# Finer expert-weight chunks loaded inside the expert loop, a fourth prefetched row pair, and a later wait for the last residual store

A Trainium2 kernel in raw Bass, reviewed for correctness before it was run.

## The reference

~~~python
import numpy as np
import jax
import jax.numpy as jnp
def _softmax(x, axis=-1):
    return jax.nn.softmax(x, axis=axis)
def _gelu(x):
    return jax.nn.gelu(x, approximate=True)
def _silu(x):
    return jax.nn.silu(x)
def _sigmoid(x):
    return jax.nn.sigmoid(x)
def _layernorm(x, axis=-1, eps=1e-05):
    m = jnp.mean(x, axis=axis, keepdims=True)
    v = jnp.var(x, axis=axis, keepdims=True)
    return (x - m) / jnp.sqrt(v + eps)
def _scatter_add(tgt, idx, src, axis=0):
    return tgt.at[idx].add(src)
def _segment_sum(src, seg, n):
    return jax.ops.segment_sum(src, seg, n)
kernel_name = 'mk_prb_d1_jaxref_r8_5e9536'
def setup_inputs(seed: int=0):
    np.random.seed(seed)
    _w = jnp.asarray
    def _L0_attn_setup():
        import jax, jax.numpy as jnp
        import numpy as np
        H = 256
        NH = 16
        NOPE = 128
        ROPE = 64
        VD = 128
        QR = 128
        KVR = 64
        ROPE_BASE = 10000.0
        EPS = 1e-06
        def rmsnorm(x, scale):
            var = jnp.mean(jnp.square(x), axis=-1, keepdims=True)
            return x * jax.lax.rsqrt(var + EPS) * scale
        def rope_cos_sin(seq_len, dim, offset=0):
            half = dim // 2
            inv_freq = 1.0 / ROPE_BASE ** (jnp.arange(half, dtype=jnp.float32) * 2.0 / dim)
            pos = jnp.arange(offset, offset + seq_len, dtype=jnp.float32)
            ang = pos[:, None] * inv_freq[None, :]
            return (jnp.cos(ang), jnp.sin(ang))
        def apply_rope_single(x, cos, sin):
            x1 = x[..., ::2]
            x2 = x[..., 1::2]
            c = cos[None, None, :, :]
            s = sin[None, None, :, :]
            rotated = jnp.stack([x1 * c - x2 * s, x1 * s + x2 * c], axis=-1)
            return rotated.reshape(x.shape)
        key = jax.random.key(seed)
        ks = jax.random.split(key, 12)
        B, S = (2, 256)
        w = lambda k, shp: jax.random.normal(k, shp, dtype=jnp.float32) * 0.02
        return {'x': jax.random.normal(ks[0], (B, S, H), dtype=jnp.float32), 'W_cq': w(ks[1], (H, QR)), 'q_scale': jnp.ones((QR,), dtype=jnp.float32), 'W_dq_nope': w(ks[2], (QR, NH * NOPE)), 'W_dq_rope': w(ks[3], (QR, NH * ROPE)), 'W_ckv': w(ks[4], (H, KVR)), 'kv_scale': jnp.ones((KVR,), dtype=jnp.float32), 'W_dk_nope': w(ks[5], (KVR, NH * NOPE)), 'W_dv': w(ks[6], (KVR, NH * VD)), 'W_krope': w(ks[7], (H, ROPE)), 'W_o': w(ks[8], (NH * VD, H))}
    _L0_attn_in = _L0_attn_setup()
    def _L0_ffn_setup():
        import jax, jax.numpy as jnp
        import numpy as np
        HID = 256
        N_EXP = 32
        F_EXP = 96
        TOP_K = 6
        F_SH = 192
        B, S = (1, 128)
        key = jax.random.key(seed)
        ks = jax.random.split(key, 8)
        s = 0.02
        return {'hidden_states': jax.random.normal(ks[0], (B, S, HID), dtype=jnp.float32), 'gate_w': jax.random.normal(ks[1], (HID, N_EXP), dtype=jnp.float32) * s, 'wg': jax.random.normal(ks[2], (N_EXP, HID, F_EXP), dtype=jnp.float32) * s, 'wu': jax.random.normal(ks[3], (N_EXP, HID, F_EXP), dtype=jnp.float32) * s, 'wd': jax.random.normal(ks[4], (N_EXP, F_EXP, HID), dtype=jnp.float32) * s, 'sg': jax.random.normal(ks[5], (HID, F_SH), dtype=jnp.float32) * s, 'su': jax.random.normal(ks[6], (HID, F_SH), dtype=jnp.float32) * s, 'sd': jax.random.normal(ks[7], (F_SH, HID), dtype=jnp.float32) * s}
    _L0_ffn_in = _L0_ffn_setup()
    _d = {'L0_attn_x': _L0_attn_in['x'], 'L0_attn_W_cq': _L0_attn_in['W_cq'], 'L0_attn_q_scale': _L0_attn_in['q_scale'], 'L0_attn_W_dq_nope': _L0_attn_in['W_dq_nope'], 'L0_attn_W_dq_rope': _L0_attn_in['W_dq_rope'], 'L0_attn_W_ckv': _L0_attn_in['W_ckv'], 'L0_attn_kv_scale': _L0_attn_in['kv_scale'], 'L0_attn_W_dk_nope': _L0_attn_in['W_dk_nope'], 'L0_attn_W_dv': _L0_attn_in['W_dv'], 'L0_attn_W_krope': _L0_attn_in['W_krope'], 'L0_attn_W_o': _L0_attn_in['W_o'], 'L0_ffn_gate_w': _L0_ffn_in['gate_w'], 'L0_ffn_wg': _L0_ffn_in['wg'], 'L0_ffn_wu': _L0_ffn_in['wu'], 'L0_ffn_wd': _L0_ffn_in['wd'], 'L0_ffn_sg': _L0_ffn_in['sg'], 'L0_ffn_su': _L0_ffn_in['su'], 'L0_ffn_sd': _L0_ffn_in['sd']}
    _x0 = _d['L0_attn_x']
    _d['L0_attn_x'] = jax.random.normal(jax.random.fold_in(jax.random.key(seed), 1), (8, 512, 256), dtype=_x0.dtype)
    del _x0
    return _d
def reference(L0_attn_x, L0_attn_W_cq, L0_attn_q_scale, L0_attn_W_dq_nope, L0_attn_W_dq_rope, L0_attn_W_ckv, L0_attn_kv_scale, L0_attn_W_dk_nope, L0_attn_W_dv, L0_attn_W_krope, L0_attn_W_o, L0_ffn_gate_w, L0_ffn_wg, L0_ffn_wu, L0_ffn_wd, L0_ffn_sg, L0_ffn_su, L0_ffn_sd):
    def _L0_attn_ref(x, W_cq, q_scale, W_dq_nope, W_dq_rope, W_ckv, kv_scale, W_dk_nope, W_dv, W_krope, W_o):
        import jax, jax.numpy as jnp
        import numpy as np
        H = 256
        NH = 16
        NOPE = 128
        ROPE = 64
        VD = 128
        QR = 128
        KVR = 64
        ROPE_BASE = 10000.0
        EPS = 1e-06
        def rmsnorm(x, scale):
            var = jnp.mean(jnp.square(x), axis=-1, keepdims=True)
            return x * jax.lax.rsqrt(var + EPS) * scale
        def rope_cos_sin(seq_len, dim, offset=0):
            half = dim // 2
            inv_freq = 1.0 / ROPE_BASE ** (jnp.arange(half, dtype=jnp.float32) * 2.0 / dim)
            pos = jnp.arange(offset, offset + seq_len, dtype=jnp.float32)
            ang = pos[:, None] * inv_freq[None, :]
            return (jnp.cos(ang), jnp.sin(ang))
        def apply_rope_single(x, cos, sin):
            x1 = x[..., ::2]
            x2 = x[..., 1::2]
            c = cos[None, None, :, :]
            s = sin[None, None, :, :]
            rotated = jnp.stack([x1 * c - x2 * s, x1 * s + x2 * c], axis=-1)
            return rotated.reshape(x.shape)
        B, S, _ = x.shape
        norm_q = rmsnorm(x @ W_cq, q_scale)
        q_nope = (norm_q @ W_dq_nope).reshape(B, S, NH, NOPE)
        q_rope = (norm_q @ W_dq_rope).reshape(B, S, NH, ROPE)
        norm_kv = rmsnorm(x @ W_ckv, kv_scale)
        k_nope = (norm_kv @ W_dk_nope).reshape(B, S, NH, NOPE)
        value = (norm_kv @ W_dv).reshape(B, S, NH, VD)
        k_rope = (x @ W_krope).reshape(B, S, 1, ROPE)
        q_nope = q_nope.transpose(0, 2, 1, 3)
        q_rope = q_rope.transpose(0, 2, 1, 3)
        k_nope = k_nope.transpose(0, 2, 1, 3)
        k_rope = k_rope.transpose(0, 2, 1, 3)
        value = value.transpose(0, 2, 1, 3)
        cos, sin = rope_cos_sin(S, ROPE, offset=0)
        q_rope = apply_rope_single(q_rope, cos, sin)
        k_rope = apply_rope_single(k_rope, cos, sin) / NH
        full_head_dim = NOPE + ROPE
        query = jnp.concatenate([q_nope, q_rope], axis=-1)
        key = jnp.concatenate([k_nope, jnp.broadcast_to(k_rope, k_nope.shape[:-1] + (ROPE,))], axis=-1)
        scale = 1.0 / jnp.sqrt(jnp.asarray(full_head_dim, dtype=x.dtype))
        scores = jnp.einsum('bhqd,bhkd->bhqk', query, key) * scale
        causal = jnp.tril(jnp.ones((S, S), dtype=jnp.bool_))
        scores = jnp.where(causal[None, None, :, :], scores, -1000000000.0)
        attn = jax.nn.softmax(scores, axis=-1)
        out = jnp.einsum('bhqk,bhkd->bhqd', attn, value)
        out = out.transpose(0, 2, 1, 3).reshape(B, S, NH * VD)
        return out @ W_o
    def _L0_ffn_ref(hidden_states, gate_w, wg, wu, wd, sg, su, sd):
        import jax, jax.numpy as jnp
        import numpy as np
        HID = 256
        N_EXP = 32
        F_EXP = 96
        TOP_K = 6
        F_SH = 192
        B, S = (1, 128)
        orig_shape = hidden_states.shape
        x = hidden_states.reshape(-1, HID)
        scores = jax.nn.sigmoid(x @ gate_w)
        topk_w, topk_i = jax.lax.top_k(scores, TOP_K)
        topk_w = topk_w / (jnp.sum(topk_w, axis=-1, keepdims=True) + 1e-20)
        combine = jnp.sum(jax.nn.one_hot(topk_i, N_EXP, dtype=topk_w.dtype) * topk_w[..., None], axis=1)
        g = jnp.einsum('td,edf->tef', x, wg)
        u = jnp.einsum('td,edf->tef', x, wu)
        act = jax.nn.silu(g) * u
        routed = jnp.einsum('tef,efd,te->td', act, wd, combine)
        routed = routed.reshape(orig_shape)
        shared = jax.nn.silu(hidden_states @ sg) * (hidden_states @ su) @ sd
        return routed + shared
    x = L0_attn_x
    xn = _layernorm(x, axis=-1)
    x = x + _L0_attn_ref(xn, L0_attn_W_cq, L0_attn_q_scale, L0_attn_W_dq_nope, L0_attn_W_dq_rope, L0_attn_W_ckv, L0_attn_kv_scale, L0_attn_W_dk_nope, L0_attn_W_dv, L0_attn_W_krope, L0_attn_W_o) + _L0_ffn_ref(xn, L0_ffn_gate_w, L0_ffn_wg, L0_ffn_wu, L0_ffn_wd, L0_ffn_sg, L0_ffn_su, L0_ffn_sd)
    return x
_drawn_inputs = setup_inputs
def setup_inputs(seed=0):
    import zlib
    import numpy as np
    out = dict(_drawn_inputs(seed))
    spreads = {'L0_attn_q_scale': (1.0, 0.6), 'L0_attn_kv_scale': (1.0, 0.6)}
    factors = {'L0_attn_W_cq': 8.0,
     'L0_attn_W_dq_nope': 8.0,
     'L0_attn_W_dq_rope': 8.0,
     'L0_attn_W_ckv': 3.257,
     'L0_attn_W_dk_nope': 8.0,
     'L0_attn_W_dv': 3.246,
     'L0_attn_W_krope': 8.0,
     'L0_attn_W_o': 3.366,
     'L0_ffn_gate_w': 8.0,
     'L0_ffn_wg': 8.0,
     'L0_ffn_wu': 8.0,
     'L0_ffn_wd': 8.0,
     'L0_ffn_sg': 3.926,
     'L0_ffn_su': 3.863,
     'L0_ffn_sd': 3.862}
    for name, (base, spread) in spreads.items():
        noise = np.random.default_rng([zlib.crc32(name.encode()), seed]).standard_normal(out[name].shape)
        drawn = base * np.exp(spread * noise) if base else spread * noise
        out[name] = jnp.asarray(drawn.astype(out[name].dtype))
    for name, factor in factors.items():
        out[name] = (out[name] * factor).astype(out[name].dtype)
    return out
~~~

## The kernel before

This version passed the check below.

Parts that the change does not touch are left out, as marked.

~~~python
from contextlib import ExitStack
import concourse.bass as bass
from concourse import mybir
F32 = mybir.dt.float32
F32R = mybir.dt.float32r
BF16 = mybir.dt.bfloat16
I32 = mybir.dt.int32
U8 = mybir.dt.uint8
ALU = mybir.AluOpType
ACT = mybir.ActivationFunctionType
AX = mybir.AxisListType
P = 128
B, S, H = 8, 512, 256
TT = S // P
KC = H // P
NH, NOPE, ROPE, VD = 16, 128, 64, 128
HALF = ROPE // 2
QR, KVR = 128, 64
NP_ = NH // 2
NE, FE, FSH, TOPK = 32, 96, 192, 6
HALFK = TOPK // 2
SC = -(-FSH // P)
NT = B * TT
HB = B // 2
GT = NT // 2
NTILE = NT * TOPK + NE
NSTEP = NT
GATHERED = [*range(GT, NT), *range(GT)]
PACE = 2
ZCOLS = 2048
ZFILLS = NTILE // 16
CW = QR + KVR + ROPE + NE
CKV, CKR, CG = QR, QR + KVR, QR + KVR + ROPE
SCALE = float((NOPE + ROPE) ** -0.5)
LN_EPS, RMS_EPS = 1e-5, 1e-6
MASKED = -1e30
PT_AT = [0, 512, 1024, 896]
PT_W = 1280
Q_ORDER = [3, 2, 1, 0]
SWAP = [(i + 16) % 32 for i in range(32)]
# ... lines 41 to 51 left out
def build(nc, x, wc, wqr, nopeT, dkT, dvT, wo, qscale, kvscale, rope, route_row, tile_no, wgu, wd, sgu, sd, out):
    with ExitStack() as top:
        def sem(name):
            return top.enter_context(nc.semaphore(name))
        def dram(name, shape, dt=F32):
            return nc.dram_tensor(name, shape, dt, kind="Internal").ap()
# ... lines 58 to 64 left out
        wvo_dram = dram("wvo_dram", (2, P, NP_, H))
        sorted_x = dram("sorted_x", (NTILE * P, H))
        sorted_y = dram("sorted_y", (NTILE * P, H))
        tile_expert = dram("tile_expert", (2, P), U8)
        def sb(name, shape, dt=F32):
            return top.enter_context(nc.sbuf_tensor(name, shape, dt))
# ... lines 71 to 77 left out
        done = HeadsDone(sem)
        weights = ExpertWeights(nc, top, sem)
        owner_stored = sem("owner_stored")
        ps = top.enter_context(nc.psum_tensor("ps", [P, 8, 512], F32))
        with ExitStack() as ctx:
            attention(nc, ctx, sem, x, wc, wqr, nopeT, dkT, dvT, wo, qscale, kvscale, rope, route_row, tile_no, sgu, sd,
                      xn_dram, base_dram, nqt_dram, nkv_dram, kt_dram, wq_dram, wvo_dram, rope_dram, sorted_x, tile_expert,
                      comb, slot_of, slot_top, slot_no, ident, owner, owner_stored, mask, done, ps, weights, wgu, wd)
        with ExitStack() as ctx:
            last = LastHeads(nc, ctx, sem)
            experts(nc, sem, last, rope_dram, nqt_dram, kt_dram, nkv_dram, wq_dram, wvo_dram, done,
                    wgu, wd, sorted_x, sorted_y, tile_expert, base_dram,
                    comb, slot_of, slot_top, slot_no, ident, owner_stored, ps, out, weights)
            heads_last(nc, ctx, sem, last, mask, nqt_dram, nkv_dram, base_dram, sorted_y,
                       slot_no, ident, done, ps, out, weights)
def attention(nc, ctx, sem, x, wc, wqr, nopeT, dkT, dvT, wo, qscale, kvscale, rope, route_row, tile_no, sgu, sd,
              xn_dram, base_dram, nqt_dram, nkv_dram, kt_dram, wq_dram, wvo_dram, rope_dram, sorted_x, tile_expert,
              comb, slot_of, slot_top, slot_no, ident, owner, owner_stored, mask, done, ps, weights, wgu, wd):
    def sb(name, shape, dt=F32):
        return ctx.enter_context(nc.sbuf_tensor(name, shape, dt))
# ... lines 98 to 108 left out
    wc_sb = latents(nc.sbuf_tensor("wc_sb", [P, KC, CW], F32))
    sgu_sb = latents(nc.sbuf_tensor("sgu_sb", [P, KC, 3, P], F32))
    sd_sb = latents(nc.sbuf_tensor("sd_sb", [P, SC, H], F32))
    XBUF = 3
    x_in = [latents(nc.sbuf_tensor(f"x_in{i}", [P, TT, H], F32)) for i in range(XBUF)]
    x_t = x.rearrange("b (t p) h -> b p t h", p=P)
    x_loaded = [sem(f"x_loaded{i}") for i in range(XBUF)]
    kvs_bc = latents(nc.sbuf_tensor("kvs_bc", [P, KVR], F32))
    rope_sb = latents(nc.sbuf_tensor("rope_sb", [P, 2, TT, 2, ROPE], F32))
    route_c = latents(nc.sbuf_tensor("route_c", [P, NSTEP + NE * NE], F32))
    tile_c = latents(nc.sbuf_tensor("tile_c", [P, 1], F32))
    earlier = latents(nc.sbuf_tensor("earlier", [P, P], BF16))
    every = latents(nc.sbuf_tensor("every", [P, P], BF16))
# ... lines 122 to 130 left out
    EARLY = 4
    zero_part = sorted_x.rearrange("(i p n) h -> i p (n h)", i=ZFILLS, p=P).rearrange("i p (a f) -> i p a f", f=ZCOLS)
    with ExitStack() as pctx:
        room_a, room_b, room_c = weights.rooms()
        wo_raw = room_a.sb("wo_raw", [P, NH, H])
        nope_raw = room_b.sb("nope_raw", [P, NH, QR])
# ... lines 137 to 141 left out
        qs = pctx.enter_context(nc.sbuf_tensor("qs", [P, 1], F32))
# ... lines 143 to 145 left out
        with nc.Block() as block:
            @block.sync
            def _(sp):
# ... lines 149 to 166 left out
                sp.wait_ge(zeros_made, 1)
                for i in range(EARLY):
                    sp.dma_start(zero_part[i], zeros[:].unsqueeze(1).to_broadcast([P, zero_part.shape[2], ZCOLS]))\
                        .then_inc(zeros_stored, 16)
# ... lines 171 to 237 left out
    with lctx:
        project(nc, lctx, sem, x_t, x_in, x_loaded, XBUF, wc_sb, sgu_sb, sd_sb, kvs_bc, kt_s, rope_sb, minus_half, ident, comb, ps,
                xn_dram, base_dram, nqt_dram, nkv_dram, kt_dram, tile_expert, zeros, zero_part, zeros_stored, EARLY,
                route_c, tile_c, earlier, every, slot_of, slot_top, slot_no, owner, owner_stored, nqt, nkv, x_res, done, weights)
    heads_first(nc, ctx, sem, nqt, nkv, x_res, wq_s, wvo_s, kt_s, rope_t, ident, mask, ps,
                nqt_dram, nkv_dram, wq_dram, wvo_dram, rope_dram, base_dram, xn_dram, sorted_x, slot_no, zeros, zero_part, zeros_stored, EARLY, done,
                weights, wgu, wd, tile_expert, owner_stored)
def project(nc, ctx, sem, x_t, x_in, x_loaded, XBUF, wc_sb, sgu_sb, sd_sb, kvs_bc, kt_s, rope_sb, minus_half, ident, comb, ps,
            xn_dram, base_dram, nqt_dram, nkv_dram, kt_dram, tile_expert, zeros, zero_part, zeros_stored, EARLY,
            route_c, tile_c, earlier, every, slot_of, slot_top, slot_no, owner, owner_stored, f_nqt, f_nkv, x_res, done, weights):
    def sb(name, shape, dt=F32):
        return ctx.enter_context(nc.sbuf_tensor(name, shape, dt))
    room_a, room_b, room_c = weights.rooms()
    spare = sb("spare", [P, 8])
    stats = sb("stats", [P, TT, 6])
# ... lines 253 to 259 left out
    PARTS = [slice(0, P), slice(FSH - P, P)]
    NONE = slice(0, FSH - P)
# ... lines 262 to 318 left out
    OWNER_STEP = 7
    GATE_CHAIN = 8
# ... lines 321 to 325 left out
    with nc.Block() as block:
        @block.sync
        def _(sp):
# ... lines 329 to 342 left out
            def body(i, j):
# ... lines 344 to 346 left out
                if j is not None:
                    store_tokens(j)
                if EARLY + i < ZFILLS:
                    sp.dma_start(zero_part[EARLY + i], zeros[:].unsqueeze(1).to_broadcast([P, zero_part.shape[2], ZCOLS]))\
                        .then_inc(zeros_stored, 16)
                if i > 0 and i + XBUF - 1 < B:
# ... lines 353 to 652 left out
                chain(dve.tensor_reduce(tiles_used[:], filled[:], AX.X, ALU.add))
                chain(dve.tensor_scalar(tiles_of[:], tiles_used[:], 1.0, None, ALU.max))
                no_later = route_c[:, NSTEP:].rearrange("p (e f) -> p e f", f=NE)
                chain(dve.tensor_tensor(upto[:], tiles_of[:].unsqueeze(1).to_broadcast([P, NE, NE]), no_later, ALU.mult))
                chain(dve.tensor_reduce(ends[:], upto[:], AX.X, ALU.add))
                dve.tensor_scalar(passed[:, 0, :], ends[:], tile_c[:, 0:1], None, ALU.is_le)
                chain(dve.tensor_scalar(passed[:, 1, :], ends[:], tile_c2[:, 0:1], None, ALU.is_le))
                chain(dve.tensor_reduce(owner_f[:], passed[:], AX.X, ALU.add))
                assert steps[0] == OWNER_STEP, steps[0]
                chain(dve.tensor_tensor(starts[:], ends[:], tiles_of[:], ALU.subtract))
                chain(dve.tensor_scalar(first_row[:, 0, :], starts[:], float(P), 1.0, ALU.mult, ALU.add))
                chain(dve.tensor_tensor(first_row[:, 1, :], count_ps[:, 0, :], first_row[:, 0, :], ALU.add))
                dve.wait_ge(ranked, 1)
                for g in range(2):
                    ins = dve.tensor_tensor(sum_row[:, g * GT:(g + 1) * GT, :], rank_ps[:, g],
                                            first_row[:, g, :].unsqueeze(1).to_broadcast([P, GT, NE]), ALU.add)
                chain(ins)
                chain(dve.tensor_tensor(slot_of[:], sum_row[:], mask[:], ALU.mult))
                dve.wait_ge(owner_turned, 1)
                dve.tensor_scalar(owner[:], owner_ps, float(NE - 1), None, ALU.min).then_inc(owner_ready, 1)
                for t in range(NT):
                    ins = dve.max(slot_top[:, t, :], slot_of[:, t, :])
                chain(ins)
                dve.tensor_scalar(slot_no[:], slot_top[:, :, 0:TOPK], -1.0, None, ALU.add)
            start()
            body(0, 1, None)
            for i in range(1, B - 1):
                body(i, i + 1, i - 1)
            body(B - 1, None, B - 2)
            add_shared(B - 1, 3)
            gates_pick(B - 1)
            gates_share(B - 1)
            routes()
class Room:
    def __init__(self, nc, start, size):
        self.nc, self.at, self.end = nc, start, start + size
    def sb(self, name, shape, dt=F32):
        size = 4
        for n in shape[1:]:
            size *= n
        assert self.at + size <= self.end, name
        tensor = self.nc.alloc_sbuf_tensor_at(name, shape, dt, offset=self.at)
        self.at += size
        return tensor
class ExpertWeights:
    CHUNKS = 4
    EACH = NE // CHUNKS
    UP, DOWN = 4 * NE * 2 * FE, 4 * NE * H
    AHEAD = 4
    def __init__(self, nc, ctx, sem):
        size = KC * self.UP + self.DOWN
        ctx.enter_context(nc.sbuf_tensor("expert_region", [P, size // 4], F32))
        self.nc, self.size = nc, size
        self.start = nc.sbuf_base - size
        whole = Room(nc, self.start, size)
        self.wgu = [whole.sb(f"wgu_sb{kc}", [P, NE, 2 * FE]) for kc in range(KC)]
        self.wd = whole.sb("wd_sb", [FE, NE, H])
        self.rows_in = [ctx.enter_context(nc.sbuf_tensor(f"rows_in{i}", [P, 2, H], F32)) for i in range(self.AHEAD)]
        self.expert_row = ctx.enter_context(nc.sbuf_tensor("expert_row", [1, 2 * P], U8))
        self.chunk_loaded = [sem(f"chunk_loaded{i}") for i in range(self.CHUNKS)]
        self.in_loaded = [sem(f"in_loaded{i}") for i in range(self.AHEAD)]
        self.expert_loaded = sem("expert_loaded")
    def whole(self):
        return Room(self.nc, self.start, self.size)
    def rooms(self):
        rooms, at = [], self.start
        for size in (self.UP, self.UP, self.DOWN):
            taken = size // self.CHUNKS
            rooms.append(Room(self.nc, at + taken, size - taken))
            at += size
        return rooms
    def load_chunk(self, sp, n, wgu, wd):
        part = slice(n * self.EACH, (n + 1) * self.EACH)
        for kc in range(KC):
            sp.dma_start(self.wgu[kc][:, part, :], wgu[:, kc, part, :]).then_inc(self.chunk_loaded[n], 16)
        sp.dma_start(self.wd[:, part, :], wd[:, part, :]).then_inc(self.chunk_loaded[n], 16)
    def load_first_rows(self, sp, sorted_x, tile_expert, owner_stored):
        sp.wait_ge(owner_stored, 16)
        sp.dma_start(self.expert_row[:], tile_expert.rearrange("(a g) p -> a (g p)", a=1))\
          .then_inc(self.expert_loaded, 16)
        in_pairs = sorted_x.rearrange("(r s p) h -> r p s h", s=2, p=P)
        for r in range(self.AHEAD - 1):
            sp.dma_start(self.rows_in[r][:], in_pairs[r]).then_inc(self.in_loaded[r], 16)
class HeadsDone:
    def __init__(self, sem):
        self.nqt_loaded = [sem(f"nqt_loaded{i}") for i in range(2)]
        self.nkv_loaded = [sem(f"nkv_loaded{i}") for i in range(2)]
        self.xres_loaded = sem("xres_loaded")
        self.q_ready, self.q_abs, self.q_rope, self.q_done = sem("q_ready"), sem("q_abs"), sem("q_rope"), sem("q_done")
        self.q_turned, self.norms_turned, self.norms_copied = sem("q_turned"), sem("norms_turned"), sem("norms_copied")
        self.s_ready, self.max_ready, self.exp_done = sem("s_ready"), sem("max_ready"), sem("exp_done")
        self.rinv_ready, self.spread_ready = sem("rinv_ready"), sem("spread_ready")
        self.pt_dve, self.pv_ready, self.lat_normed = sem("pt_dve"), sem("pv_ready"), sem("lat_normed")
        self.lat_hi, self.lat_lo = sem("lat_hi"), sem("lat_lo")
        self.acc_ready, self.res_added, self.res_stored = sem("acc_ready"), sem("res_added"), sem("res_stored")
def heads_first(nc, ctx, sem, nqt, nkv, x_res, wq_s, wvo_s, kt_s, rope_t, ident, mask, ps,
                nqt_dram, nkv_dram, wq_dram, wvo_dram, rope_dram, base_dram, xn_dram, sorted_x, slot_no, zeros, zero_part, zeros_stored, EARLY, done,
                weights, wgu, wd, tile_expert, owner_stored):
    def sb(name, shape, dt=F32):
        return ctx.enter_context(nc.sbuf_tensor(name, shape, dt))
    room_a, room_b, room_c = weights.rooms()
    QUART = NP_ // 2
    TILES = NT // HB
    ROWS = 4
    res = room_c.sb("f_res", [P, TT, H])
    primer = sb("f_primer", [P, 1])
    carry = sb("f_carry", [P, 2 * TT])
    xn_row = [room_c.sb(f"f_xn_row{i}", [P, H]) for i in range(ROWS)]
    carrier = sb("f_carrier", [P, ROWS])
    qa = sb("f_qa", [P, S])
    qb = sb("f_qb", [P, S])
    qt = [[room_b.sb(f"f_qt{i}{j}", [P, S]) for j in range(2)] for i in range(2)]
    negmax = sb("f_negmax", [P, 2, TT])
    rowsum = sb("f_rowsum", [P, 2, 2, TT])
    rinv = sb("f_rinv", [P, 2, 2, TT])
    spread = sb("f_spread", [P, 2, TT, 2, KVR])
    one = sb("f_one", [P, 1])
    prob = room_a.sb("f_prob", [P, 2, TT, S])
    pt = room_b.sb("f_pt", [P, 2, PT_W])
    norms = sb("f_norms", [P, S])
    lat = sb("f_lat", [P, 2, S])
    lat_s = [room_c.sb("f_lat_hi", [P, NP_, S], F32R), sb("f_lat_lo", [P, NP_, S], F32R)]
    q_ps = [ps[:, 0, :], ps[:, 1, :]]
    s_ps = [ps[:, 2, :], ps[:, 3, :]]
    norms_ps = ps[:, 0, :]
    pt_ps = ps[:, 4:7, :].rearrange("p b n -> p (b n)")
    o_ps = ps[:, 7, :]
# ... lines 780 to 786 left out
    lat_hi, lat_lo = done.lat_hi, done.lat_lo
    acc_ready, res_added, res_stored = done.acc_ready, done.res_added, done.res_stored
    unit_ready, pt_ready, pt_act = sem("first_unit_ready"), sem("first_pt_ready"), sem("first_pt_act")
    scattered = [sem(f"scattered{i}") for i in range(ROWS)]
# ... lines 791 to 793 left out
    TAIL = 6
# ... lines 795 to 808 left out
                return self.last, 1, p - QUART + 2
            if par == 0 and p in (NP_ - 2, NP_ - 1):
                return self.now, 0, p - NP_ + 2
            return None
    def pipeline(step):
        def run(eng):
            for g in range(NH // 2):
                step(Batches(0, None, 1), g)
            for b in range(HB - 1):
                for g in range(NH // 2, NH):
                    step(Batches(b, None, b + 1), g)
                for g in range(NH // 2):
                    step(Batches(b + 1, b, None), g)
            for g in range(NH // 2, NH + TAIL):
                step(Batches(HB - 1, None, None), g)
        return run
    def unit(b, g, k=0):
        return TT * (NH * b + g) + k
    with nc.Block() as block:
        @block.sync
        def _(sp):
            def fill(i):
                sp.dma_start(zero_part[i], zeros[:].unsqueeze(1).to_broadcast([P, zero_part.shape[2], ZCOLS]))\
                    .then_inc(zeros_stored, 16)
            def during(b):
                sp.wait_ge(q_ready, 2 * (NP_ * b + QUART))
                sp.dma_start(nqt[0][:].bitcast(F32), nqt_dram[b + 1]).then_inc(nqt_loaded[0], 16)
                sp.wait_ge(pv_ready, NP_ * b + QUART)
                sp.dma_start(nkv[0][:], nkv_dram[b + 1]).then_inc(nkv_loaded[0], 16)
                sp.wait_ge(q_ready, 2 * (NP_ * b + NP_))
                sp.dma_start(nqt[1][:].bitcast(F32), nqt_dram[b + 1]).then_inc(nqt_loaded[1], 16)
                sp.wait_ge(res_added, 4 * b + 2)
                sp.dma_start(x_res[:], base_t[b + 1]).then_inc(xres_loaded, 16)
                sp.wait_ge(pv_ready, NP_ * b + NP_)
                sp.dma_start(nkv[1][:], nkv_dram[b + 1]).then_inc(nkv_loaded[1], 16)
                sp.wait_ge(res_added, 4 * b + 4)
                sp.dma_start(base_dram[bass.ds(TT * b, TT)].rearrange("t p h -> p t h"), res[:]).then_inc(res_stored, 16)
            for i in range(EARLY + B, ZFILLS):
                fill(i)
            during(0)
            during(1)
            for k in range(2):
                sp.dma_start(wq_dram[k], wq_s[k][:].bitcast(F32)).then_inc(kept, 16)
                sp.dma_start(wvo_dram[k], wvo_s[k][:].bitcast(F32)).then_inc(kept, 16)
            sp.dma_start(rope_dram, rope_t[:]).then_inc(kept, 16)
            weights.load_chunk(sp, 0, wgu, wd)
            for b in range(2, HB - 1):
                during(b)
            sp.wait_ge(kept, 16 * 5)
            for buf in range(ROWS):
                sp.wait_ge(scattered[buf], 16 * TOPK * (NT // ROWS))
            weights.load_first_rows(sp, sorted_x, tile_expert, owner_stored)
            sp.wait_ge(res_added, 4 * HB)
            sp.dma_start(base_dram[TT * (HB - 1):TT * HB].rearrange("t p h -> p t h"), res[:]).then_inc(res_stored, 16)
            sp.wait_ge(res_stored, 16 * HB + 16)
        @block.gpsimd
        def _(pool):
            def scatter(t, half):
                buf = t % ROWS
                if half == 0:
                    if t == 0:
                        pool.wait_ge(zeros_stored, 16 * ZFILLS)
                    pool.wait_ge(row_loaded[buf], 16 * (t // ROWS) + 16)
                    pool.tensor_tensor(carrier[:, buf:buf + 1], one[:], one[:], ALU.mult)
                for k in range(HALFK * half, HALFK * (half + 1)):
                    pool.indirect_dma_start(sorted_x, bass.IndirectOffsetOnAxis(ap=slot_no[:, t, k:k + 1], axis=0),
                                            xn_row[buf][:], None).then_inc(scattered[buf], 16)
            def latent_lo(b, q):
                pool.wait_ge(lat_hi, NP_ * b + q + 1)
                pool.tensor_tensor(lat_s[1][:, q, :], lat[:, q % 2, :], lat_s[0][:, q, :].bitcast(F32),
                                   ALU.subtract).then_inc(lat_lo, 1)
            def spread_inverses(b, p):
                pool.wait_ge(rinv_ready, NP_ * b + p + 1)
                pool.tensor_tensor(spread[:, p % 2], rinv[:, p % 2].rearrange("p i t -> p t i").unsqueeze(3)
                                   .to_broadcast([P, TT, 2, KVR]),
                                   one[:].unsqueeze(2).unsqueeze(3).to_broadcast([P, TT, 2, KVR]), ALU.mult)                    .then_inc(spread_ready, 1)
            def step(bt, g):
                p, par = divmod(g, 2)
                if par == 0 and bt.back(g, 2):
                    b, h = bt.back(g, 2)
                    spread_inverses(b, h // 2)
                if par == 1 and bt.back(g, 5):
                    b, h = bt.back(g, 5)
                    latent_lo(b, h // 2)
                if g < NH:
                    scatter(TILES * bt.now + p, par)
            pool.memset(one[:], 1.0).then_inc(unit_ready, 1)
            pool.wait_ge(unit_ready, 1)
            pipeline(step)(pool)
            for buf in range(ROWS):
                pool.wait_ge(scattered[buf], 16 * TOPK * (NT // ROWS))
        @block.tensor
        def _(pe):
            def queries(b, p, after_piece=None):
                if not (b == 0 and p == 0):
                    pe.wait_ge(q_abs, NH * b + 2 * p)
                    pe.wait_ge(q_rope, NP_ * b + p)
                if NP_ * b + p > 2:
                    pe.wait_ge(norms_copied, NP_ * b + p - 2)
                if p % QUART == 0:
# ... lines 909 to 914 left out
            def scores(b, g, k):
                n = Q_ORDER[k]
                if k == 0:
                    pe.wait_ge(q_turned, NH * b + g + 1)
                    pe.wait_ge(q_abs, NH * b + g + 1)
                if not (isinstance(b, int) and unit(b, g, k) < 2):
                    pe.wait_ge(max_ready, unit(b, g, k) - 1)
                w = (n + 1) * P
# ... lines 923 to 941 left out
            def values(b, p):
# ... lines 943 to 946 left out
                pe.wait_ge(pt_dve, NH * b + 2 * p + 2)
                if not (isinstance(b, int) and b == 0 and p == 0):
                    pe.wait_ge(lat_normed, NP_ * b + p)
                for kt in range(TT):
# ... lines 951 to 1045 left out
        def _(dve):
# ... lines 1047 to 1071 left out
            def latent_norm(b, p):
                if not (isinstance(b, int) and NP_ * b + p < 2):
                    dve.wait_ge(lat_lo, NP_ * b + p - 1)
                dve.wait_ge(pv_ready, NP_ * b + p + 1)
                dve.wait_ge(norms_copied, NP_ * b + p + 1)
                dve.tensor_tensor(lat[:, p % 2, :], o_ps, norms[:], ALU.mult).then_inc(lat_normed, 1)
            def residual(b, rnd, tp):
                if rnd == 0 and tp == 0:
                    dve.wait_ge(xres_loaded, 16 * b + 16)
                    dve.wait_ge(res_stored, 16 * b + 16)
                if rnd == 1:
                    dve.wait_ge(res_added, 4 * b + tp + 1)
# ... lines 1084 to 1097 left out
            def step(bt, g):
# ... lines 1099 to 1120 left out
                if par == 0 and bt.back(g, 1):
                    turned(*bt.back(g, 1))
            dve.memset(primer[:], 0.0).then_inc(res_stored, 16)
            queries_rope(0, 0)
            queries_sum(0, 0, 0)
# ... lines 1126 to 1128 left out
def heads_last(nc, ctx, sem, last, mask, nqt_dram, nkv_dram, base_dram, sorted_y,
               slot_no, ident, done, ps, out, weights):
    def sb(name, shape, dt=F32):
        return ctx.enter_context(nc.sbuf_tensor(name, shape, dt))
    room = weights.whole()
    QUART = NP_ // 2
    NROW = 3
# ... lines 1136 to 1169 left out
    lat_hi, lat_lo = done.lat_hi, done.lat_lo
    acc_ready, res_added, res_stored = done.acc_ready, done.res_added, done.res_stored
    unit_ready, pt_ready, pt_act = sem("last_unit_ready"), sem("last_pt_ready"), sem("last_pt_act")
    merged = sem("merged")
# ... lines 1174 to 1180 left out
    TAIL = 6
    LAST = B - HB
# ... lines 1183 to 1223 left out
    with nc.Block() as block:
        @block.sync
        def _(sp):
# ... lines 1227 to 1229 left out
            def store_out(b):
                sp.wait_ge(res_added, 4 * b + 4)
                sp.dma_start(out_t[b], res[:]).then_inc(res_stored, 16)
            def during(b):
                sp.wait_ge(q_ready, 2 * (NP_ * b + QUART))
# ... lines 1235 to 1246 left out
            store_out(B - 1)
            sp.wait_ge(res_stored, 16 * B + 16)
            sp.wait_ge(base_kept, 16 * len(GATHERED) + 16)
        @block.gpsimd
# ... lines 1251 to 1284 left out
        def _(pe):
# ... lines 1286 to 1300 left out
            def scores(b, g, k):
                n = Q_ORDER[k]
                if k == 0:
                    pe.wait_ge(q_turned, NH * b + g + 1)
                    pe.wait_ge(q_abs, NH * b + g + 1)
                if not (isinstance(b, int) and unit(b, g, k) < 2):
                    pe.wait_ge(max_ready, unit(b, g, k) - 1)
                w = (n + 1) * P
# ... lines 1309 to 1326 left out
            def values(b, p):
# ... lines 1328 to 1330 left out
                pe.wait_ge(pt_act, turns(b) + 2 * p + 2)
                if not (isinstance(b, int) and b == 0 and p == 0):
                    pe.wait_ge(lat_normed, NP_ * b + p)
                for kt in range(TT):
# ... lines 1335 to 1438 left out
        def _(dve):
# ... lines 1440 to 1449 left out
            def add_row(c, par, n, k):
                if k == 0:
                    dve.wait_ge(gathered[par], 16 * TOPK * n + 16 * TOPK)
                    dve.wait_ge(rows_base[par], 16 * n + 16)
                    if not (isinstance(c, int) and c == 0):
                        dve.wait_ge(base_kept, 16 * c)
                dve.wait_ge(totalled, TOPK * c + (NROW * TOPK + k))
# ... lines 1457 to 1470 left out
            def latent_norm(b, p):
                if not (isinstance(b, int) and NP_ * b + p < 2):
                    dve.wait_ge(lat_lo, NP_ * b + p - 1)
                dve.wait_ge(pv_ready, NP_ * b + p + 1)
                dve.wait_ge(norms_copied, NP_ * b + p + 1)
                dve.tensor_tensor(lat[:, p % 2, :], o_ps, norms[:], ALU.mult).then_inc(lat_normed, 1)
            def residual(b, rnd, tp):
                if rnd == 0 and tp == 0:
                    dve.wait_ge(res_stored, 16 * b + 16)
                if rnd == 1:
                    dve.wait_ge(merged, b - HB + 1)
# ... lines 1482 to 1547 left out
class LastHeads:
    def __init__(self, nc, ctx, sem):
        def sb(name, shape, dt=F32):
            return ctx.enter_context(nc.sbuf_tensor(name, shape, dt))
# ... lines 1552 to 1580 left out
def experts(nc, sem, last, rope_dram, nqt_dram, kt_dram, nkv_dram, wq_dram, wvo_dram, done,
            wgu, wd, sorted_x, sorted_y, tile_expert, base_dram,
            comb, slot_of, slot_top, slot_no, ident, owner_stored, ps, out, weights):
    with ExitStack() as ctx:
        sorted_tiles(nc, ctx, sem, last, rope_dram, nqt_dram, kt_dram, nkv_dram, wq_dram, wvo_dram, done, comb, slot_of, slot_top,
                     wgu, wd, sorted_x, sorted_y, ident, ps, weights)
def sorted_tiles(nc, ctx, sem, last, rope_dram, nqt_dram, kt_dram, nkv_dram, wq_dram, wvo_dram, done, comb, slot_of, slot_top,
                 wgu, wd, sorted_x, sorted_y, ident, ps, weights):
    def sb(name, shape, dt=F32):
        return ctx.enter_context(nc.sbuf_tensor(name, shape, dt))
    ITER = 32
    PAIRS = ITER // 2
    NIT = NTILE // ITER
    AHEAD, EACH = weights.AHEAD, weights.EACH
    rows_in, wgu_sb, wd_sb, expert_row = weights.rows_in, weights.wgu, weights.wd, weights.expert_row
    in_loaded, chunk_loaded, expert_loaded = weights.in_loaded, weights.chunk_loaded, weights.expert_loaded
    rows_out = [sb(f"rows_out{i}", [P, 2, H]) for i in range(2)]
    xt = [sb(f"xt_e{i}", [P, KC, P]) for i in range(2)]
    hidden = [sb(f"hidden{i}", [P, FE]) for i in range(2)]
    act_f = [sb(f"act_f{i}", [P, FE]) for i in range(2)]
    at = [sb(f"at{i}", [FE, P]) for i in range(2)]
    ALL_LAST = sum((NE - 1) << 8 * k for k in range(4))
    primer = sb("primer_b", [P, 4])
    xt_ps = [ps[:, i, 0:H] for i in range(2)]
    gu_ps = [ps[:, 2 + i, 0:2 * FE] for i in range(2)]
    at_ps = [ps[0:FE, 4 + i, 0:P] for i in range(2)]
    y_ps = [ps[:, 6 + i, 0:H] for i in range(2)]
    out_stored = [sem(f"rows_stored{i}") for i in range(2)]
    xt_ready, xt_copied = sem("ext_ready"), sem("ext_copied")
    gu_ready, silu_done, act_done = sem("gu_ready"), sem("silu_done"), sem("act_done")
    at_ready, at_copied = sem("at_ready"), sem("at_copied")
    y_ready, y_copied = sem("y_ready"), sem("y_copied")
    in_pairs = sorted_x.rearrange("(r s p) h -> r p s h", s=2, p=P)
    out_pairs = sorted_y.rearrange("(r s p) h -> r p s h", s=2, p=P)
    def iterations(eng, body):
        for i in range(NIT):
            body(i)
    def tile(i, j, lag):
        c = ITER * i + j - lag
        return None if isinstance(c, int) and not 0 <= c < NTILE else c
    with nc.Block() as block:
        @block.sync
        def _(sp):
            def load(r, at):
                if not (isinstance(r, int) and r < AHEAD):
                    sp.wait_ge(xt_ready, 2 * r + (2 - 2 * AHEAD))
                sp.dma_start(rows_in[at][:], in_pairs[r]).then_inc(in_loaded[at], 16)
            def store(r, par):
                sp.wait_ge(y_copied, 2 * r + 2)
                sp.dma_start(out_pairs[r], rows_out[par][:]).then_inc(out_stored[par], 16)
            def body(i):
                for d in range(PAIRS):
                    if i == 1:
                        last.load(sp, d, rope_dram, nqt_dram, kt_dram, nkv_dram, wq_dram, wvo_dram, done)
                    r = PAIRS * i + d
                    if not (isinstance(i, int) and r + AHEAD - 1 >= NTILE // 2):
                        load(r + AHEAD - 1, (d + AHEAD - 1) % AHEAD)
                    if not (isinstance(i, int) and r < 2):
                        store(r - 2, d % 2)
            for n in range(1, weights.CHUNKS):
                weights.load_chunk(sp, n, wgu, wd)
            iterations(sp, body)
            for r in range(NTILE // 2 - 2, NTILE // 2):
                store(r, r % 2)
            for par in range(2):
                sp.wait_ge(out_stored[par], 16 + 16 * (NTILE // 4))
        @block.tensor
        def _(pe):
            pe.wait_ge(expert_loaded, 16)
            words = expert_row[:].bitcast(I32)
            def steps(i, js):
                read = {}
                def read_experts(j):
                    first = ITER // 4 * i + j // 4
                    read[j // 4] = pe.value_load(words[0:1, bass.ds(first, 1)], min_val=0, max_val=ALL_LAST)
                def expert_of(j):
                    if j // 4 not in read:
                        read_experts(j)
                    return (read[j // 4] >> 8 * (j % 4)) & (NE - 1)
                for j in js:
                    par = j % 2
                    c = tile(i, j, 0)
                    if c is not None:
                        if par == 0:
                            pe.wait_ge(in_loaded[j // 2 % AHEAD], 16 * (PAIRS // AHEAD * i + j // (2 * AHEAD)) + 16)
                        for kc in range(KC):
                            mm = pe.transpose(xt_ps[par][:, kc * P:(kc + 1) * P],
                                              rows_in[j // 2 % AHEAD][:, par, kc * P:(kc + 1) * P], ident[:])
                        mm.then_inc(xt_ready, 1)
                    c = tile(i, j, 1)
                    if c is not None:
                        owner = expert_of(j - 1)
                        pe.wait_ge(xt_copied, c + 1)
                        if c % EACH == 0 and c // EACH < weights.CHUNKS:
                            pe.wait_ge(chunk_loaded[c // EACH], 16 * (KC + 1))
                        for kc in range(KC):
                            mm = pe.matmul(gu_ps[1 - par], xt[1 - par][:, kc, :],
                                           wgu_sb[kc][:, bass.ds(owner, 1), :].rearrange("p a f -> p (a f)"),
                                           start=kc == 0, stop=kc == KC - 1)
                        mm.then_inc(gu_ready, 1)
                    if j % 4 == 0 and tile(i, j, 0) is not None:
                        read_experts(j)
                    c = tile(i, j, 2)
                    if c is not None:
                        pe.wait_ge(act_done, c + 1)
                        pe.transpose(at_ps[par], act_f[par][:], ident[:]).then_inc(at_ready, 1)
                    c = tile(i, j, 3)
                    if c is not None:
                        owner = expert_of(j - 3)
                        pe.wait_ge(at_copied, c + 1)
                        if not (isinstance(c, int) and c < 2):
                            pe.wait_ge(y_copied, c - 1)
                        pe.matmul(y_ps[1 - par], at[1 - par][:],
# ... lines 1694 to 1741 left out
def kernel(**inputs):
# ... lines 1743 to 1760 left out
    arrays = {
# ... lines 1762 to 1772 left out
        "tile_no": np.arange(P, dtype=np.float32).reshape(P, 1),
        "wgu": up.transpose(2, 1, 0, 3),
        "wd": arr("ffn_wd").transpose(1, 0, 2),
        "sgu": rows(np.concatenate([arr("ffn_sg"), arr("ffn_su")], axis=1)),
        "sd": rows(np.concatenate([arr("ffn_sd"), np.zeros((SC * P - FSH, H), np.float32)])),
# ... lines 1778 to 1780 left out
    for name, a in arrays.items():
        a = np.ascontiguousarray(a)
        given[f"in_{name}"] = a
        args.append(nc.dram_tensor(f"in_{name}", a.shape, mybir.dt.from_np(a.dtype), kind="ExternalInput").ap())
    args.append(nc.dram_tensor("out", (B, S, H), F32, kind="ExternalOutput").ap())
# ... lines 1786 to 1789 left out
~~~

## The change

The expert weights are split into eight chunks of four experts instead of four chunks of eight. Two chunks are loaded early during the first attention heads, so the rooms keep their size, and the other six are issued one every second pair in the first iteration of the expert loop, between row loads and stores. All four `rows_in` buffers are filled before the expert phase starts. The wait for the last residual store of the first heads moves to the end of the expert phase, so that the store overlaps the start of the expert work.

~~~diff
--- before.py
+++ after.py
@@ -694,10 +694,11 @@
         tensor = self.nc.alloc_sbuf_tensor_at(name, shape, dt, offset=self.at)
         self.at += size
         return tensor
 class ExpertWeights:
-    CHUNKS = 4
+    CHUNKS = 8
     EACH = NE // CHUNKS
+    EARLY = 2
     UP, DOWN = 4 * NE * 2 * FE, 4 * NE * H
     AHEAD = 4
     def __init__(self, nc, ctx, sem):
         size = KC * self.UP + self.DOWN
@@ -716,9 +717,9 @@
         return Room(self.nc, self.start, self.size)
     def rooms(self):
         rooms, at = [], self.start
         for size in (self.UP, self.UP, self.DOWN):
-            taken = size // self.CHUNKS
+            taken = self.EARLY * size // self.CHUNKS
             rooms.append(Room(self.nc, at + taken, size - taken))
             at += size
         return rooms
     def load_chunk(self, sp, n, wgu, wd):
@@ -730,9 +731,9 @@
         sp.wait_ge(owner_stored, 16)
         sp.dma_start(self.expert_row[:], tile_expert.rearrange("(a g) p -> a (g p)", a=1))\
           .then_inc(self.expert_loaded, 16)
         in_pairs = sorted_x.rearrange("(r s p) h -> r p s h", s=2, p=P)
-        for r in range(self.AHEAD - 1):
+        for r in range(self.AHEAD):
             sp.dma_start(self.rows_in[r][:], in_pairs[r]).then_inc(self.in_loaded[r], 16)
 class HeadsDone:
     def __init__(self, sem):
         self.nqt_loaded = [sem(f"nqt_loaded{i}") for i in range(2)]
@@ -850,18 +851,18 @@
             for k in range(2):
                 sp.dma_start(wq_dram[k], wq_s[k][:].bitcast(F32)).then_inc(kept, 16)
                 sp.dma_start(wvo_dram[k], wvo_s[k][:].bitcast(F32)).then_inc(kept, 16)
             sp.dma_start(rope_dram, rope_t[:]).then_inc(kept, 16)
-            weights.load_chunk(sp, 0, wgu, wd)
+            for n in range(weights.EARLY):
+                weights.load_chunk(sp, n, wgu, wd)
             for b in range(2, HB - 1):
                 during(b)
             sp.wait_ge(kept, 16 * 5)
             for buf in range(ROWS):
                 sp.wait_ge(scattered[buf], 16 * TOPK * (NT // ROWS))
             weights.load_first_rows(sp, sorted_x, tile_expert, owner_stored)
             sp.wait_ge(res_added, 4 * HB)
             sp.dma_start(base_dram[TT * (HB - 1):TT * HB].rearrange("t p h -> p t h"), res[:]).then_inc(res_stored, 16)
-            sp.wait_ge(res_stored, 16 * HB + 16)
         @block.gpsimd
         def _(pool):
             def scatter(t, half):
                 buf = t % ROWS
@@ -1629,22 +1630,23 @@
                 sp.wait_ge(y_copied, 2 * r + 2)
                 sp.dma_start(out_pairs[r], rows_out[par][:]).then_inc(out_stored[par], 16)
             def body(i):
                 for d in range(PAIRS):
+                    if i == 0 and d % 2 == 0 and weights.EARLY + d // 2 < weights.CHUNKS:
+                        weights.load_chunk(sp, weights.EARLY + d // 2, wgu, wd)
                     if i == 1:
                         last.load(sp, d, rope_dram, nqt_dram, kt_dram, nkv_dram, wq_dram, wvo_dram, done)
                     r = PAIRS * i + d
-                    if not (isinstance(i, int) and r + AHEAD - 1 >= NTILE // 2):
+                    if AHEAD <= r + AHEAD - 1 < NTILE // 2:
                         load(r + AHEAD - 1, (d + AHEAD - 1) % AHEAD)
                     if not (isinstance(i, int) and r < 2):
                         store(r - 2, d % 2)
-            for n in range(1, weights.CHUNKS):
-                weights.load_chunk(sp, n, wgu, wd)
             iterations(sp, body)
             for r in range(NTILE // 2 - 2, NTILE // 2):
                 store(r, r % 2)
             for par in range(2):
                 sp.wait_ge(out_stored[par], 16 + 16 * (NTILE // 4))
+            sp.wait_ge(done.res_stored, 16 * HB + 16)
         @block.tensor
         def _(pe):
             pe.wait_ge(expert_loaded, 16)
             words = expert_row[:].bitcast(I32)
~~~

## The check

The check is the build for the chip, then a run in the instruction-level simulator with its race detector on. The run must end, and the outputs must be finite and agree with the reference within bounds. The ways it can end:

A. it passes
B. a data race: two accesses to the same memory (SBUF, PSUM or DRAM) that nothing orders, a PSUM bank conflict among them
C. a semaphore race: a wait that different increments can meet, or an increment or clear that is not ordered with a wait and can change what the wait sees
D. deadlock or hang: instructions wait on each other for ever, whether the build finds the cycle, the simulator stops, or the run times out
E. NaN or inf turns up in an output or on the way
F. wrong values: finite, but they differ from the reference by more than the check allows
G. a read of memory that was never written or still holds another tile's data, or an access out of bounds
H. the build refuses the kernel: no space, an operand or instruction that the hardware rules do not allow, or a check of the builder such as low-precision accumulation
I. the chip stops the program with an error

## The review, before the run

**Least trusted: the last `res` store against chunk 2.** `heads_first` ends on SP with `sp.dma_start(base_dram[TT * (HB - 1):TT * HB]..., res[:]).then_inc(res_stored, 16)`. The old next line, `sp.wait_ge(res_stored, 16 * HB + 16)`, is gone from there. The wait now sits after all iterations of `sorted_tiles`, so what must not touch `res` before it?

`res = room_c.sb("f_res", [P, TT, H])` is the first tensor of `room_c`, inside the expert region.
- The third room starts at `start + 2*UP + taken`, with `taken = EARLY * DOWN // CHUNKS = 2 * 32768 // 8 = 8192`.
- `f_res` takes 4 * 256 * 4 = 4096 bytes per partition, so it covers bytes 8192..12287 of the down region.
- `wd_sb` starts at `start + 2*UP` with 1024 bytes per expert. Chunk 2 is experts 8..11, which is bytes 8192..12287. The overlap is exact, on partitions 0..95.

At `i == 0, d == 0` the new body calls `weights.load_chunk(sp, 2, wgu, wd)` first. No SP wait stands between the store and `sp.dma_start(self.wd[:, part, :], ...)`. A block boundary orders the engines, but this store, an SP DMA in flight, is ordered against the load only by its semaphore. The old explicit wait at the block's end served that purpose.

Other waits on `res_stored` do not help. DVE's `residual` in `heads_first` waits at most for `16 * (HB - 1) + 16`, one store short. `heads_last` waits for `16 * HB + 16`, but only after the expert phase.

Both DMAs are on the SP queue, which is not an ordering either. The Trainium skill, "DMA: Bandwidth & Descriptors", says that nothing orders DMAs across the 16 engines. The store spreads 128 partitions and the load 96, so one partition's read and write can fall to different engines. This is an unordered write after read on SBUF. If the write wins, `base_dram` of batch 3 receives weights.

**Chunk waits in PE.** `c // EACH < CHUNKS` with `EACH = 4` waits for chunk n at tile 4n. Every expert owns at least one tile (`tiles_of` is at least 1), so tile c's expert is at most c. Each chunk semaphore receives 3 * 16 = 48, and the wait is `16 * (KC + 1) = 48`. Safe.

**Deadlock.** Chunk n is issued at d = 2(n - 2). The step before it waits at most for `xt_ready` 2d - 2 and `y_copied` 2d - 4, so only tiles well below 4n are needed. Chunk 7 goes out at d = 10 of 16. No cycle.

**Rows.** `load_first_rows` now loads pairs 0..3. The loop's condition `AHEAD <= r + AHEAD - 1 < NTILE // 2` starts at pair 4 and stops at 111. Each pair is loaded once, `in_loaded[3]` still receives 16 for pair 3, and buffer 0 is refilled only after `xt_ready` reaches 2. The early read of `sorted_x` pair 3 follows the `scattered` waits. Safe.

**Early chunks.** Chunks 0 and 1 hold experts 0..7, exactly the `taken` quarter. They do not touch the rooms. Safe.

**Other room tensors.** `f_prob`, `f_qt`, `f_pt` and `f_lat_hi` are used by compute engines, which have finished at the block boundary. `f_xn_row` is read by the scatters, whose semaphores are waited on. Only `f_res` has a DMA still in flight.

**DRAM.** `base_dram` is not passed to `sorted_tiles`. The moved wait precedes the gather phase's reads, so that side is safe.

**Build and numerics.** There are four more semaphores, shapes stay consistent, and the arithmetic is unchanged.

Chances: A 13%, B 79%, C 2%, D 1%, E 0.5%, F 2%, G 1%, H 1%, I 0.5%.

Forecast: B.

## The result

The version failed with a data race.

~~~text
RaceCondition: Single-core race (core 0)
WRITE(wd_sb_51) without proper synchronization with prior op READ(f_res_1877) that updates res_stored to 80, but this WRITE only waited on res_stored >= 64. Both are SDMA packets (numbered per (queue, engine) ring, over the whole run, in the order their producers registered them): prior is packets on HWDGE queue of SP (qSPDynamicHW) engines 0,1,2,3,4,5,6,7,8,9,10,11,12,13,14,15 (#115 on engine 0); current is packets on HWDGE queue of SP (qSPDynamicHW) engines 0,1,2,3,4,5,6,7,8,9,10,11,12,13,14,15 (#118 on engine 0): the two DMAs spray these bytes over their engines differently (or the simulato [cut]
Prior Instruction I-1953 :  SP DMACopy wait:S[res_added]>=16 out=[dt.float32@base_dram_set+393216:[[256, 128], [32768, 4], [1, 256]]] in=[dt.float32@f_res_1877_set:[[1024, 128], [256, 4], [1, 256]]] queue=qSPDynamicHW mode=Copy oob_is_err=True cce_op=AluOpType.bypass single_packet=False ant_dge_precooked=True  update:S[res_stored]+=16
Current Instruction I-8068 :  SP DMACopy out=[dt.float32@wd_sb_51_set+2048:[[8192, 96], [1, 1024]]] in=[dt.float32@in_wd_set+2048:[[8192, 96], [1, 1024]]] queue=qSPDynamicHW mode=Copy oob_is_err=True cce_op=AluOpType.bypass single_packet=False ant_dge_precooked=True  update:S[chunk_loaded2]+=16
~~~

## The repair

A later version passed the same check. Against the failing version:

~~~diff
--- before.py
+++ after.py
@@ -749,35 +749,35 @@
 def heads_first(nc, ctx, sem, nqt, nkv, x_res, wq_s, wvo_s, kt_s, rope_t, ident, mask, ps,
                 nqt_dram, nkv_dram, wq_dram, wvo_dram, rope_dram, base_dram, xn_dram, sorted_x, slot_no, zeros, zero_part, zeros_stored, EARLY, done,
                 weights, wgu, wd, tile_expert, owner_stored):
     def sb(name, shape, dt=F32):
         return ctx.enter_context(nc.sbuf_tensor(name, shape, dt))
     room_a, room_b, room_c = weights.rooms()
     QUART = NP_ // 2
     TILES = NT // HB
     ROWS = 4
-    res = room_c.sb("f_res", [P, TT, H])
+    res = sb("f_res", [P, TT, H])
     primer = sb("f_primer", [P, 1])
     carry = sb("f_carry", [P, 2 * TT])
     xn_row = [room_c.sb(f"f_xn_row{i}", [P, H]) for i in range(ROWS)]
     carrier = sb("f_carrier", [P, ROWS])
     qa = sb("f_qa", [P, S])
     qb = sb("f_qb", [P, S])
     qt = [[room_b.sb(f"f_qt{i}{j}", [P, S]) for j in range(2)] for i in range(2)]
     negmax = sb("f_negmax", [P, 2, TT])
     rowsum = sb("f_rowsum", [P, 2, 2, TT])
     rinv = sb("f_rinv", [P, 2, 2, TT])
     spread = sb("f_spread", [P, 2, TT, 2, KVR])
     one = sb("f_one", [P, 1])
     prob = room_a.sb("f_prob", [P, 2, TT, S])
     pt = room_b.sb("f_pt", [P, 2, PT_W])
     norms = sb("f_norms", [P, S])
-    lat = sb("f_lat", [P, 2, S])
+    lat = room_c.sb("f_lat", [P, 2, S])
     lat_s = [room_c.sb("f_lat_hi", [P, NP_, S], F32R), sb("f_lat_lo", [P, NP_, S], F32R)]
     q_ps = [ps[:, 0, :], ps[:, 1, :]]
     s_ps = [ps[:, 2, :], ps[:, 3, :]]
     norms_ps = ps[:, 0, :]
     pt_ps = ps[:, 4:7, :].rearrange("p b n -> p (b n)")
     o_ps = ps[:, 7, :]
     acc_ps = ps[:, 1, :].rearrange("p (t n) -> p t n", t=2)
     nqt_loaded, nkv_loaded, xres_loaded = done.nqt_loaded, done.nkv_loaded, done.xres_loaded
     q_ready, q_abs, q_rope, q_done = done.q_ready, done.q_abs, done.q_rope, done.q_done
@@ -1627,31 +1627,32 @@
                     sp.wait_ge(xt_ready, 2 * r + (2 - 2 * AHEAD))
                 sp.dma_start(rows_in[at][:], in_pairs[r]).then_inc(in_loaded[at], 16)
             def store(r, par):
                 sp.wait_ge(y_copied, 2 * r + 2)
                 sp.dma_start(out_pairs[r], rows_out[par][:]).then_inc(out_stored[par], 16)
             def body(i):
                 for d in range(PAIRS):
                     if i == 0 and d % 2 == 0 and weights.EARLY + d // 2 < weights.CHUNKS:
                         weights.load_chunk(sp, weights.EARLY + d // 2, wgu, wd)
+                    if i == 1 and d == 0:
+                        sp.wait_ge(done.res_stored, 16 * HB + 16)
                     if i == 1:
                         last.load(sp, d, rope_dram, nqt_dram, kt_dram, nkv_dram, wq_dram, wvo_dram, done)
                     r = PAIRS * i + d
                     if AHEAD <= r + AHEAD - 1 < NTILE // 2:
                         load(r + AHEAD - 1, (d + AHEAD - 1) % AHEAD)
                     if not (isinstance(i, int) and r < 2):
                         store(r - 2, d % 2)
             iterations(sp, body)
             for r in range(NTILE // 2 - 2, NTILE // 2):
                 store(r, r % 2)
             for par in range(2):
                 sp.wait_ge(out_stored[par], 16 + 16 * (NTILE // 4))
-            sp.wait_ge(done.res_stored, 16 * HB + 16)
         @block.tensor
         def _(pe):
             pe.wait_ge(expert_loaded, 16)
             words = expert_row[:].bitcast(I32)
             def steps(i, js):
                 read = {}
                 def read_experts(j):
                     first = ITER // 4 * i + j // 4
                     read[j // 4] = pe.value_load(words[0:1, bass.ds(first, 1)], min_val=0, max_val=ALL_LAST)
~~~

## Which parts matter

Each of these was run through the same check:

- only the part of the repair at lines 758 to 758 (from `res = room_c.sb("f_res", [P, TT, H])`) of the failing version: passed the check
- only the part of the repair at lines 774 to 774 (from `lat = sb("f_lat", [P, 2, S])`) of the failing version: was refused by the build ("AssertionError: f_lat_hi /   line 83, in build: attention(nc, ctx, sem, x, wc, wqr, nopeT, dkT, dvT, wo, qscale, kvscale, rope, route_row, tile_no, sgu, sd, /   line 242, in attention: heads_first(nc, ctx, sem, nqt, nkv, x_res, wq_s, wvo_s, kt_s, rope_t, ident, mask, ps,")
- only the part of the repair at lines 1636 to 1636 (from `if i == 1:`) of the failing version: failed with a data race, as before
- only the part of the repair at lines 1648 to 1648 (from `sp.wait_ge(done.res_stored, 16 * HB + 16)`) of the failing version: failed with a data race, as before

## Why

**The fault.** Three facts meet in the failing version.

- `res = room_c.sb("f_res", [P, TT, H])` places `f_res` at the start of the third room. That room begins `2 * 32768 // 8 = 8192` bytes into the down region, and `f_res` takes 4 * 256 * 4 = 4096 bytes per partition, so it covers bytes 8192 to 12287.
- `self.wd[:, part, :]` of chunk 2 is experts 8 to 11 at 1024 bytes each, which is the same 4096 bytes on partitions 0 to 95. The tool shows it: the write starts at element 2048 (8192 bytes) and has 1024 elements per partition, on 96 partitions.
- The change removed `sp.wait_ge(res_stored, 16 * HB + 16)` after the last residual store and put it after all expert iterations. Chunk 2 is issued first thing in the loop, at `i == 0`, `d == 0`.

**How the message comes about.** `res_stored` starts with 16 from the `primer` memset and gains 16 per store. The stores of batches 0 to 2 bring it to 64, and the last brings it to 80. The last store waits for `res_added` 4 * HB = 16, as printed.

The most that anything before it requires of `res_stored` is DVE's `16 * b + 16` at b = 3, which is 64. This matches "this WRITE only waited on res_stored >= 64" against a read that "updates res_stored to 80". On SP the store is followed by the two `wgu` DMAs of chunk 2 and then its `wd` DMA, which agrees with packets #115 and #118 on engine 0. Both use one queue, but the tool's message, which is cut off, gives as one possible reason that they spray the bytes over the engines differently, in which case queue order does not cover them.

**The repair.** `res = sb("f_res", [P, TT, H])` removes the fault. Alone it passed, with the wait still at the end of the expert phase. It is a cure for this collision: `f_res` leaves the expert region, so no load of an expert chunk writes its bytes. Its new place belongs to `attention`'s context, which closes before the expert phase, so later tensors may be given those bytes; the run found no race there.

`lat = room_c.sb("f_lat", [P, 2, S])` has nothing to do with the race. `room_c` holds 32768 - 8192 = 24576 bytes, and `f_res` (4096), four `f_xn_row` (4096) and `f_lat_hi` (16384) fill it exactly. `f_lat` is 4096 bytes, so alone it overflows and the build stops with an assertion at `f_lat_hi`. In the full repair it takes the space that `f_res` left. The run of line 758 alone shows that the space it saves outside the room was not needed to build.

The new wait at `i == 1 and d == 0` raced as before when applied alone. It comes a whole iteration after chunk 2, since chunks 2 to 7 are all issued at `i == 0`. Deleting the wait at the end also raced as before, since it takes an ordering away and adds none.

**Not settled.** The runs do not show whether the moved wait is needed together with the other lines; line 758 passes without it. Putting the old wait back before the first `load_chunk` of the expert loop should also order the pair, at the price of the overlap; not run.

## On a chip

It could do harm: "DMA: Bandwidth & Descriptors" in the Trainium skill says that nothing orders DMAs across the 16 engines, and the tool's message, which is cut off, gives as one possible reason that the two DMAs spread these bytes over the engines differently. If the `wd` load overtook the store on some partition, weights would land in batch 3's rows of `base_dram`. How often the timing would allow it is not shown, and no chip run is given.

## The review in hindsight

The forecast was right, and the cause it named is the one in the tool message: the same store, the same chunk and the same bytes. The step that decided it was following the removed line to its buffer instead of to its destination. `base_dram` alone would have made the moved wait look safe, and the review found that side safe too. It then asked "so what must not touch `res` before it?" and computed the byte range of `f_res` in the third room against that of chunk 2.

The second useful step was to look for any other wait that could stand in. It found that DVE's `residual` reaches only `16 * (HB - 1) + 16`, which is the 64 that the tool printed. It also refused to count the shared SP queue as an ordering, and the different spread over engines that it argued from 128 against 96 partitions is a reason that the tool's message gives before it is cut off. Its statement "Only `f_res` has a DMA still in flight" agrees with the run in which moving `f_res` alone passed.

## What to carry to other kernels

When a wait on a DMA store is moved later, check the store's source buffer as well as its destination: the bytes stay in use until the completion semaphore is full. If the source sits in a region that a later phase fills again, compute both byte ranges and find the first write into them after the old place of the wait. Issuing both DMAs from one engine does not order them when they spread the bytes over the engines differently. A wait inserted after that first write does not help, as the run of the `i == 1` wait alone shows.
